# A change to a kernel

A Trainium2 kernel in raw Bass. Each change is traced through the code before it is run; then its result is given, and at the end why.

## The inputs

The reference program's inputs, by name, type and shape:

~~~text
x: float32 [32, 256, 256]
cond_1024: float32 [32, 256]
ctx_1024: float32 [32, 256, 256]
L0_xcond_W_mod: float32 [256, 1536]
L0_xcond_b_mod: float32 [1536]
L0_xcond_W_qkv: float32 [256, 768]
L0_xcond_b_qkv: float32 [768]
L0_xcond_W_proj: float32 [256, 256]
L0_xcond_b_proj: float32 [256]
L0_xcond_W_qc: float32 [256, 256]
L0_xcond_b_qc: float32 [256]
L0_xcond_W_kvc: float32 [256, 512]
L0_xcond_b_kvc: float32 [512]
L0_xcond_W_cproj: float32 [256, 256]
L0_xcond_b_cproj: float32 [256]
L0_xcond_W_mlp1: float32 [256, 1024]
L0_xcond_b_mlp1: float32 [1024]
L0_xcond_W_mlp2: float32 [1024, 256]
L0_xcond_b_mlp2: float32 [256]
~~~

## The kernel

This version passes the check below. Parts that the changes do not touch are left out, as marked.

~~~python
from contextlib import ExitStack
import concourse.bass as bass
from concourse import mybir
F32 = mybir.dt.float32
F16 = mybir.dt.float16
ALU = mybir.AluOpType
ACT = mybir.ActivationFunctionType
AX_X = mybir.AxisListType.X
P = 128
LN_EPS = 1e-6
TILES = 16
SHIFT_UNIT = 64.0
# ... lines 13 to 35 left out
BANK = {
# ... lines 37 to 39 left out
AHEAD = {
# ... lines 41 to 54 left out
    31: {"max_cross": 2, "exp_cross": 8, "k": -1, "k_hi": -1, "r_back_self": 1, "qc_lo": 1, "normc": 4,
        "split_cross": 2, "m_cross": 3, "m_copy_cross": 4, "o_gather_cross": 7, "o_recip_cross": 8,
        "o_norm_cross": 2, "o_hi_cross": 2, "cproj": -4, "x3": -10, "ln3": -9, "norm3": -8, "t3": -8, "t3_hi": -8,
        "t3_lo": -8, "xm": -8, "mlp1_0": -8, "mlp1_1": -8, "mlp1_2": -8, "mlp1_3": -8, "gelu": -8, "g_hi_0": -4,
        "g_hi_1": -4, "g_hi_2": -2, "g_hi_3": -2, "g_lo_0": 2, "g_lo_1": 2, "g_lo_2": 2, "g_lo_3": 1, "mlp2_1": 1,
        "mlp2_2": 3, "mlp2_3": -4, "y": -2, "y_add": -2, "store": -1},
}
# ... lines 62 to 70 stand in the diff
    def __init__(self, n):
        self.n, self.pair, self.u = n, n // 2, n % 2
def moment(step, n):
    lag, half, slot = PLAN[step]
    return ((n + lag) * 2 + half) * TILES + slot - AHEAD.get(n, {}).get(step, 0)
# ... lines 76 to 100 left out
        for bank in set(BANK.values()):
# ... lines 102 to 105 left out
        self.last = max(max(at for _, at in self.steps), max(self.av))
def block_kernel(nc, x, cond, ctx_in, W_mod, b_mod, W_qkv, b_qkv, W_proj, b_proj, W_qc, b_qc, W_kvc, b_kvc,
                 W_cproj, b_cproj, W_mlp1, b_mlp1, W_mlp2, b_mlp2, out):
    NB, T, D = x.shape
    F = W_mlp1.shape[1]
    C, FC = D // P, F // P
    NH = 16
    HD = D // NH
    assert (NB, T, D, HD, C, FC) == (32, 256, 256, 16, 2, 8)
    PAIRS = NH // 2
    KINDS = ("self", "cross")
# ... lines 117 to 120 left out
    with ExitStack() as stack:
# ... lines 122 to 125 left out
        def sem(name):
            return stack.enter_context(nc.semaphore(name))
        def sems(name):
            return [sem(f"{name}_{u}") for u in range(2)]
        max_ps, exp_ps, o_ps, dense_ps = psum("max_ps", 2), psum("exp_ps", 2), psum("o_ps", 1), psum("dense_ps", 3)
# ... lines 131 to 134 left out
        w_hi = {n: sb(f"{n}_hi", [P, *s], F16) for n, s in w_shapes.items()}
        w_lo = {n: sb(f"{n}_lo", [P, *s], F16) for n, s in w_shapes.items()}
        ident = sb("ident", [P, P])
        ident16 = sb("ident16", [P, P], F16)
# ... lines 139 to 141 left out
        cols_a_all = sb("cols_a_all", [P, NB, 6])
# ... lines 143 to 149 left out
        X3 = sb("X3", [P, 2, D])
        Y = sb("Y", [P, 2, D])
# ... lines 152 to 160 left out
        rows_b = sb("rows_b", [P, 2, 2, D])
# ... lines 162 to 164 left out
        V = {k: sb(f"V_{k}", [P, 2, 2, NH, 2 * HD]) for k in KINDS}
# ... lines 166 to 170 left out
        o_sb = {k: sb(f"o_sb_{k}", [P, 2, C * T]) for k in KINDS}
        o_n = {k: sb(f"o_n_{k}", [P, C, T]) for k in KINDS}
        o_d = {k: sb(f"o_d_{k}", [P, 32]) for k in KINDS}
        o_r = {k: sb(f"o_r_{k}", [P, 32]) for k in KINDS}
        o_rb = {k: sb(f"o_rb_{k}", [P, C, T]) for k in KINDS}
        ot = {k: sb(f"ot_{k}", [P, 2, C, T], F16) for k in KINDS}
        G = sb("G", [P, FC, T])
        g_split = sb("g_split", [P, 2, FC, T], F16)
# ... lines 179 to 183 left out
        ready = {n: sem(f"ready_{n}") for n in BANK}
        taken = {n: sem(f"taken_{n}") for n in BANK}
        max_ready = {k: sem(f"max_ready_{k}") for k in KINDS}
        max_taken = {k: sem(f"max_taken_{k}") for k in KINDS}
        exp_ready = {k: sem(f"exp_ready_{k}") for k in KINDS}
        exp_taken = {k: sem(f"exp_taken_{k}") for k in KINDS}
        av_done = {k: sem(f"av_done_{k}") for k in KINDS}
        mh_step = {k: sem(f"mh_step_{k}") for k in KINDS}
        o_copied = {k: sem(f"o_copied_{k}") for k in KINDS}
        o_recip = {k: sem(f"o_recip_{k}") for k in KINDS}
        o_mult = {k: sem(f"o_mult_{k}") for k in KINDS}
        ot_hi, ot_lo = ({k: sem(f"{n}_{k}") for k in KINDS} for n in ("ot_hi", "ot_lo"))
        stats_done, mv_done = ({k: sem(f"{n}_{k}") for k in LN} for n in ("stats", "mv"))
        norm_step = {k: sem(f"norm_step_{k}") for k in LN}
# ... lines 198 to 204 stand in the diff
        mrow_in = {k: sems(f"mrow_{k}") for k in KINDS}
        o_n_in, o_d_in, r_out, o_rb_in = (
            {k: sems(f"{n}_{k}") for k in KINDS} for n in ("o_n_in", "o_d_in", "r_out", "o_rb_in"))
        bias_in, cond_in, late_in = sem("bias_in"), sem("cond_in"), sem("late_in")
        mod_in, mod_rest_in, b_mod_in = sem("mod_in"), sem("mod_rest_in"), sem("b_mod_in")
        w_in = [sem(f"w_in_{i}") for i in range(4)]
        w_hi_done, w_lo_done, mlp2_lo_done = sem("w_hi_done"), sem("w_lo_done"), sem("mlp2_lo_done")
# ... lines 212 to 223 stand in the diff
        def dmas(b, n):
            return (b.pair + 1) * (16 * n)
        def wait_dmas_before(eng, pair_of_sems, b, n):
            if b.n == 0:
                return
            eng.wait_ge(pair_of_sems[1 - b.u], dmas(Batch(b.n - 1), n))
# ... lines 230 to 234 left out
        stage = {"qkv": flat(probs)[:, 0:C * 3 * D], "proj": flat(probs)[:, C * 3 * D:C * 4 * D], "mlp1": flat(G),
                 "kvc": flat(o_sb["self"]), "qc": flat(o_n["self"]), "cproj": flat(o_n["cross"]),
                 "mlp2": g_split[:].rearrange("p s f t -> p (s f t)").bitcast(F32)}
        staged = {n: t.rearrange("p (k n) -> p k n", k=w_shapes[n][0]) for n, t in stage.items()}
        W_ORDER = ("qkv", "mlp1", "kvc", "proj", "qc", "cproj", "mlp2")
        w_wait = {"qkv": (0, 16), "mlp1": (1, 16), "kvc": (2, 64), "proj": (2, 64), "qc": (2, 64), "cproj": (2, 64),
                  "mlp2": (3, 16)}
# ... lines 242 to 248 stand in the diff
        PLAIN_COLS = {"qkv": slice(2 * D, 3 * D), "qc": None, "kvc": slice(D, 2 * D)}
        def w_parts(name, w):
            parts = []
# ... lines 252 to 262 left out
        MOD = room[0:NB, 0:6 * D]
        b_mod_rows = flat(probs)[0:NB, C * 4 * D:C * 4 * D + 6 * D]
        room2 = k_stack["cross"][:].rearrange("p u a b -> p (u a b)").bitcast(F32)
        cnd, cexp, cden, crec = (room2[0:NB, i * D:(i + 1) * D] for i in range(4))
        csil, v_bias = room2[0:NB, 4 * D:5 * D], room2[0:NB, 5 * D:6 * D]
        wm = V["self"][:].rearrange("p u t h d -> p (u t h d)")
        wm2 = V["cross"][:].rearrange("p u t h d -> p (u t h d)")
# ... lines 270 to 272 left out
        cT = sb("cT", [P, C, NB])
        shT = sb("shT", [P, 2, 4, NB], F16)
# ... lines 275 to 277 left out
        b_qk_col = sb("b_qk_col", [P, 2 * C])
        b_m1_col = sb("b_m1_col", [P, FC])
        b_kvc_col = sb("b_kvc_col", [P, 2 * C])
        def three(eng, dst, a_hi, a_lo, b_hi, b_lo, first=True, last=True):
            eng.matmul(dst, a_hi, b_hi, start=first, stop=False)
            eng.matmul(dst, a_hi, b_lo, start=False, stop=False)
            return eng.matmul(dst, a_lo, b_hi, start=False, stop=last)
# ... lines 285 to 287 left out
        def _(sp):
# ... lines 289 to 322 left out
            def sp_wait(s, value):
                if value > 0:
                    sp.wait_ge(s, value)
# ... lines 326 to 339 left out
            def do_stack(b, n):
# ... lines 341 to 346 left out
                for sign, parts in ((1, (1, 2) if n[0] == "q" else (0, 1)), (0, (0,) if n[0] == "q" else (2,))):
                    sp_wait(hi_done[n] if sign else taken[n], b.n + 1)
                    stack_of = (q_stack if n[0] == "q" else k_stack)[kind]
                    for part in parts:
                        for ab in range(2):
                            at = 64 * ab + HD * part
                            nc.sync.dma_start(stack_of[at:at + HD, b.u], split[n][64 * ab:64 * ab + 64, sign]
                                              ).then_inc(stacked[n][b.u], 16)
            def mrow(b, kind):
                sp_wait(taken[f"m_{kind}"], b.n + 1)
# ... lines 357 to 362 stand in the diff
                    sp.wait_ge(w_lo_done, w_turn("qc" if kind == "self" else "cproj"))
                sp_wait(o_copied[kind], b.n * 4 + 4)
                nc.sync.dma_start(o_d[kind][:], o_sb[kind][1:P:32].rearrange("p g (a e) -> p (g a) e", e=32)
                                  ).then_inc(o_d_in[kind][b.u], 16)
                sp_wait(ot_lo[kind], b.n)
                for g in range(2):
                    nc.sync.dma_start(o_n[kind][64 * g:64 * g + 64], o_sb[kind][0:P:2, g]
                                      ).then_inc(o_n_in[kind][b.u], 16)
# ... lines 371 to 374 left out
            def r_fetch(b, kind):
                sp_wait(r_out[kind][b.u], dmas(b, 1))
                sp_wait(o_mult[kind], b.n)
                for g in range(2):
                    rows = r_dram[kind][b.u, :, g]
                    (j_step, j_n), (e_step, e_n) = [tuple(v) for v in rows.ap]
                    nc.sync.dma_start(o_rb[kind][64 * g:64 * g + 64],
# ... lines 382 to 387 stand in the diff
            def at(slot, due):
                if due("rows_out"):
                    rows_out()
# ... lines 391 to 405 left out
                for n in split:
                    if (b := due(f"stack_{n}")):
# ... lines 408 to 448 stand in the diff
                    for c in range(C):
                        mm = pe.matmul(exp_ps[0:NB, i], cT[:, c], (wm, wm2)[c][:, (i + 1) * 2 * D:(i + 2) * 2 * D],
                                       start=c == 0, stop=c == C - 1)
                mm.then_inc(pe_set, 1)
            def mod_turn():
                pe.wait_ge(dve_set, dve_value["mod_add"])
                for i in range(2 * C):
                    mm = pe.transpose(o_ps[:, 0, i * NB:(i + 1) * NB], MOD[:, 3 * D + i * P:3 * D + (i + 1) * P],
                                      ident[0:NB, 0:NB])
                mm.then_inc(pe_set, 1)
            def shift():
# ... lines 460 to 476 left out
            def row_c():
# ... lines 478 to 480 left out
                for c in range(C):
                    mm = three(pe, exp_ps[0:NB, 1, 0:D], vcT[:, 0, c], vcT[:, 1, c], w_hi["cproj"][:, c],
                               w_lo["cproj"][:, c], c == 0, c == C - 1)
                mm.then_inc(pe_set, 1)
            def gate():
                pe.wait_ge(dve_set, dve_value["row_v_out"])
                pe.wait_ge(w_lo_done, w_turn("proj"))
                for c in range(C):
                    mm = three(pe, o_ps[0:NB, 0, D:2 * D], vbT[:, 0, c], vbT[:, 1, c], w_hi["proj"][:, c],
                               w_lo["proj"][:, c], c == 0, c == C - 1)
                mm.then_inc(pe_set, 1)
            def tenant(b, unit):
                if (prev := line.tenant_before.get((unit, b.n))):
                    pe.wait_ge(taken[prev[0]], prev[1] + 1)
                return dense_ps[:, BANK[unit]]
            def turn(b, unit, k):
# ... lines 497 to 503 stand in the diff
                mm.then_inc(ready[unit], 1)
            def features_out(b, unit, src, name, col):
                if b.n == 0:
                    pe.wait_ge(w_lo_done, w_turn(name))
                ps = tenant(b, unit)
                for m in range(2):
                    for c in range(C):
                        w = slice(col + m * P, col + (m + 1) * P)
                        mm = three(pe, ps[:, m * T:(m + 1) * T], w_hi[name][:, c, w], w_lo[name][:, c, w],
                                   src[:, 0, c], src[:, 1, c], c == 0, c == C - 1)
                mm.then_inc(ready[unit], 1)
            def tokens_out(b, unit, src, name, col):
                if b.n == 0:
                    pe.wait_ge(w_lo_done, w_turn(name))
                ps = tenant(b, unit)
                for t in range(2):
                    tok = slice(t * P, (t + 1) * P)
                    for c in range(C):
                        mm = three(pe, ps[:, t * D:(t + 1) * D], src[:, 0, c, tok], src[:, 1, c, tok],
                                   w_hi[name][:, c, col:col + D], w_lo[name][:, c, col:col + D], c == 0, c == C - 1)
                mm.then_inc(ready[unit], 1)
            def turn_maxima(b, kind):
                pe.wait_ge(mh_step[kind], b.n * 2 + 2)
                ps = tenant(b, f"m_{kind}")
                for qt in range(2):
                    mm = pe.transpose(ps[:, 0:P].bitcast(F16)[:, qt * P:(qt + 1) * P],
                                      mh_wide[kind][:, 32 * qt:32 * qt + P], ident16[:])
                mm.then_inc(ready[f"m_{kind}"], 1)
            def mlp2_part(b, part):
                t, half = part // 2, part % 2
# ... lines 534 to 546 stand in the diff
                p = t // 2
                if t == 0:
                    for n in (("q", "k") if kind == "self" else ("qc", "kc")):
                        pe.wait_ge(stacked[n][b.u], dmas(b, STACK_DMAS[n]))
                    if kind == "self" and b.n == 0:
                        pe.wait_ge(dve_set, 3)
# ... lines 553 to 556 left out
                for qt in range(2):
                    for ab in range(2):
                        rows = slice(64 * ab, 64 * ab + PART)
                        mm = pe.matmul(max_ps[:, ab, qt * T:(qt + 1) * T], q_stack[kind][rows, b.u, p, qt * P:(qt + 1) * P],
# ... lines 561 to 580 left out
            def values(kind, b, g):
# ... lines 582 to 588 left out
                elif (prev := line.exp_before.get((kind, b.n))):
                    pe.wait_ge(o_copied[prev[0]], prev[1] * 4 + 4)
                for kt in range(2):
                    for j in range(4):
                        tile = 4 * g + j
                        mm = pe.matmul(o_ps[32 * j:32 * j + 32, 0, (g % 2) * T:(g % 2 + 1) * T],
                                       V[kind][:, b.u, kt, 4 * g + j], probs[:, tile % 8, kt * T:(kt + 1) * T],
                                       start=kt == 0, stop=kt == 1, tile_position=(0, 32 * j),
# ... lines 597 to 602 stand in the diff
                    mod_turn()
                if due("shift"):
                    shift()
                if due("row_v"):
                    row_v()
                if due("row_c"):
                    row_c()
# ... lines 610 to 658 left out
        def _(act):
            def split_weight(name):
                s, value = w_wait[name]
                act.wait_ge(w_in[s], value)
                for src, dst, scale in w_parts(name, w_hi[name]):
                    last = nc.scalar.activation(dst, src, ACT.Copy, scale=scale)
                last.then_inc(w_hi_done, 1)
            act.wait_ge(cond_in, 16)
            nc.scalar.activation(cexp, cnd, ACT.Exp, scale=-1.0).then_inc(act_set, 1)
            for n in range(2):
                for a in range(2):
# ... lines 670 to 676 stand in the diff
                wait_count(act, ready[reader], b.n)
                if scales is None:
                    last = nc.scalar.activation(xt[k][:, 0].rearrange("p c t -> p (c t)"), bank(unit), ACT.Copy)
                else:
                    for c in range(C):
                        last = nc.scalar.activation(xt[k][:, 0, c], bank(unit)[:, c * T:(c + 1) * T], ACT.Copy,
                                                    scale=scales[c])
                last.then_inc(hi_done[unit], 1)
            def bank(unit):
                return dense_ps[:, BANK[unit]]
# ... lines 687 to 693 left out
            def keep_values(b, unit, kind):
# ... lines 695 to 698 left out
                nc.scalar.activation(V[kind][:, b.u].rearrange("p t h (e n) -> p (t h) e n", n=2)[:, :, :, 0],
                                     bank(unit).rearrange("p (h e) -> p h e", e=HD), ACT.Copy).then_inc(taken[unit], 1)
            def gelu_hi(b, i):
                act.wait_ge(taken[f"mlp1_{i}"], b.n + 1)
                if i == 0:
                    if b.n == 0:
                        act.wait_ge(mlp2_lo_done, 1)
# ... lines 706 to 712 stand in the diff
                    kind, b, t = e
                    if t % 4 == 0:
                        if t >= 8:
                            act.wait_ge(av_done[kind], b.n * 4 + t // 4 - 1)
                        elif (prev := line.exp_before.get((kind, b.n))):
# ... lines 718 to 722 left out
                if (v := line.av.get(slot)):
                    kind, b, g = v
                    act.wait_ge(av_done[kind], b.n * 4 + g + 1)
                    if g == 0:
                        if kind == "self" and b.n == 0:
                            act.wait_ge(w_lo_done, w_turn("kvc"))
                        wait_dmas_before(act, o_d_in[kind], b, 1)
                        wait_dmas_before(act, o_n_in[kind], b, 2)
# ... lines 731 to 737 stand in the diff
                if (b := due("tc_hi")):
                    turn_hi(b, "tc", "c", None)
                if (b := due("kc_hi")):
                    if b.n == 0:
                        act.wait_ge(dve_set, dve_value["columns"])
# ... lines 743 to 749 left out
                if (b := due("gelu")):
                    nc.scalar.activation(gelu_primer[:], neg_half[:, 0:1], ACT.Gelu_apprx_tanh)
                    wait_count(act, g_lo, b.n * 4)
                    for i in range(4):
                        act.wait_ge(ready[f"mlp1_{i}"], b.n + 1)
                        for m in range(2):
                            f = 2 * i + m
                            last = nc.scalar.activation(G[:, f], bank(f"mlp1_{i}")[:, m * T:(m + 1) * T],
# ... lines 758 to 770 stand in the diff
                if (b := due("v_hi")):
                    keep_values(b, "v", "self")
                if (b := due("t2_hi")):
# ... lines 774 to 778 left out
        def _(dve):
# ... lines 780 to 782 left out
            chain = sem("dve_chain")
            links = [0]
            def then(ins):
                links[0] += 1
                ins.then_inc(chain, 1)
                dve.wait_ge(chain, links[0])
            then(nc.vector.tensor_scalar_add(cden, cexp, 1.0))
            then(nc.vector.reciprocal(crec, cden))
            nc.vector.tensor_tensor(csil, cnd, crec, ALU.mult).then_inc(dve_set, 1)
            dve.wait_ge(pe_set, 1)
            nc.vector.tensor_copy(cT[:].rearrange("p c b -> p (c b)"), dense_ps[:, 0, 0:C * NB]).then_inc(dve_set, 1)
            def split_weight(name):
                dve.wait_ge(w_hi_done, w_turn(name))
                for (src, dst, scale), (_, hi, _) in zip(w_parts(name, w_lo[name]), w_parts(name, w_hi[name])):
# ... lines 797 to 818 stand in the diff
                    part = slice((i + 1) * 2 * D, (i + 2) * 2 * D)
                    last = nc.vector.tensor_tensor(MOD[:, part], exp_ps[0:NB, i], b_mod_rows[:, part], ALU.add)
                last.then_inc(dve_set, 1)
            def shift_split():
                dve.wait_ge(pe_set, pe_value["mod_turn"])
                turned = o_ps[:, 0, 0:4 * NB].rearrange("p (i c b) -> p i c b", i=2, c=C)
                nc.vector.tensor_copy(shT[:, 0, 2:4], turned[:, 0]).then_inc(dve_set, 1)
# ... lines 826 to 829 left out
            def columns():
# ... lines 831 to 855 left out
                nc.vector.tensor_tensor(bc_row, exp_ps[0:NB, 1, 0:D], b_rows["cproj"], ALU.add)
                nc.vector.tensor_tensor(gb_m, MOD[:, 5 * D:6 * D], b_rows["mlp2"], ALU.mult).then_inc(dve_set, 1)
# ... lines 858 to 861 left out
            def bank(unit):
                return dense_ps[:, BANK[unit]]
# ... lines 864 to 883 left out
            def project_lo(b, n, biases):
                dve.wait_ge(hi_done[n], b.n + 1)
                for c in range(C):
                    last = nc.vector.scalar_tensor_tensor(out=split[n][:, 0, c], in0=bank(n)[:, c * T:(c + 1) * T],
# ... lines 888 to 890 left out
            def split_maxima(b, kind):
                wait_count(dve, ready[f"m_{kind}"], b.n)
                dve.wait_ge(max_taken[kind], (b.n + 1) * TILES)
                view = mh[kind].rearrange("p q a s r -> p (q a) s r")
                top = mx[kind][:].rearrange("p q a r -> p (q a) r")
                nc.vector.tensor_scalar_mul(view[:, :, 0], top, -1.0 / SHIFT_UNIT).then_inc(mh_step[kind], 1)
                dve.wait_ge(mh_step[kind], b.n * 2 + 1)
# ... lines 898 to 906 stand in the diff
                    shift_split()
                if due("columns"):
                    columns()
                if due("shift_out"):
                    shift_out()
                if due("row_v_out"):
                    row_v_out()
# ... lines 914 to 925 left out
                if (m := line.max.get(slot)):
                    kind, b, t = m
                    dve.wait_ge(max_ready[kind], b.n * TILES + t + 2)
                    nc.vector.tensor_reduce(mx[kind][:, :, :, t // 2].rearrange("p q a -> p a q"),
                                            max_ps[:].rearrange("p a (q k) -> p a q k", q=2), AX_X, ALU.max
                                            ).then_inc(max_taken[kind], 2)
                if (b := due("ln1")):
# ... lines 933 to 943 stand in the diff
                if (b := due("x3")):
                    dve.wait_ge(ready["cproj"], b.n + 1)
                    dve.wait_ge(xc_done, b.n + 1)
                    wait_count(dve, y_done, b.n)
                    nc.vector.tensor_tensor(X3[:].rearrange("p t d -> p (t d)"), bank("cproj"),
                                            XC[:, b.u].rearrange("p t d -> p (t d)"), ALU.add).then_inc(taken["cproj"], 1)
# ... lines 950 to 958 left out
                if (b := due("x2")):
# ... lines 960 to 962 left out
                    nc.vector.tensor_tensor(X2[:, b.u], bank("proj").rearrange("p (t d) -> p t d", t=2),
                                            rows_a[:, b.u, 0:1].to_broadcast([P, 2, D]), ALU.mult).then_inc(taken["proj"], 1)
                if (b := due("ln2")):
                    dve.wait_ge(x2_done, b.n + 1)
                    statistics(b, "2", X2[:, b.u])
                if (b := due("t1_lo")):
                    turn_lo(b, "t1", "1", [cols_a_all[:, b.n, 4 + c:5 + c] for c in range(C)])
                if (b := due("q_lo")):
# ... lines 971 to 982 stand in the diff
                    project_lo(b, "qc", [cols_c[:, c:c + 1] for c in range(C)])
                if (b := due("lnc")):
                    dve.wait_ge(c_in[b.u], dmas(b, 1))
# ... lines 986 to 988 left out
        def _(pool):
            nc.gpsimd.memset(ident[:], 0.0).then_inc(ident_zero, 1)
            pool.wait_ge(ident_zero, 1)
# ... lines 992 to 998 stand in the diff
            def v_ones_set():
                pool.wait_ge(pe_set, pe_value["mod_rest"])
                for kind in KINDS:
                    last = nc.gpsimd.memset(V[kind][:], 1.0)
                last.then_inc(v_ones, 1)
            def lo_mlp2():
                pool.wait_ge(w_hi_done, len(W_ORDER))
                nc.gpsimd.tensor_tensor(w_lo["mlp2"][:], staged["mlp2"], w_hi["mlp2"][:], ALU.subtract
                                        ).then_inc(mlp2_lo_done, 1)
# ... lines 1008 to 1010 left out
            def normalise(b, k, src):
# ... lines 1012 to 1019 left out
                for t in range(2):
                    last = nc.gpsimd.tensor_scalar(xn[k][:, t], src[:, t], nm[k][:, t:t + 1], rs[k][:, t:t + 1],
                                                   ALU.add, ALU.mult)
                last.then_inc(norm_step[k], 1)
            def at(slot, due):
                if due("v_ones"):
                    v_ones_set()
                if due("lo_mlp2"):
                    lo_mlp2()
# ... lines 1029 to 1035 stand in the diff
                if (b := due("norm1")):
                    normalise(b, "1", X[:, b.u])
                if (b := due("xr")):
                    pool.wait_ge(rows_a_in[b.u], dmas(b, 1))
                    wait_count(pool, x2_done, b.n)
                    nc.gpsimd.tensor_tensor(XR[:], X[:, b.u], rows_a[:, b.u, 1:2].to_broadcast([P, 2, D]), ALU.add
# ... lines 1042 to 1052 left out
                if (b := due("xm")):
                    pool.wait_ge(taken["cproj"], b.n + 1)
                    pool.wait_ge(rows_b_in[b.u], dmas(b, 1))
                    pool.wait_ge(norm_step["3"], b.n * 3 + 3)
                    nc.gpsimd.tensor_tensor(X3[:], X3[:], rows_b[:, b.u, 1:2].to_broadcast([P, 2, D]), ALU.add
# ... lines 1058 to 1069 stand in the diff
                if (b := due("norm2")):
                    normalise(b, "2", X2[:, b.u])
                if (b := due("normc")):
# ... lines 1073 to 1090 left out
~~~

## The check

Each version is built for the chip and then run in the instruction-level simulator with its race detector on. The run must end, and the outputs must be finite and agree with the reference within bounds. A version can fail by a data race, a semaphore race, a deadlock, NaN or inf, wrong values, a read of memory that it has not written, or a refusal by the build. The simulator fills memory that was never written with NaN and refuses most reads of bytes that still belong to an earlier tile. The race detector takes semaphore waits and drains, with what follows from them, as order. Queue order serves between TensorE's matmuls and transposes, except in the row-tile case below; on another engine it does not order a compute instruction's write after an earlier compute instruction's read, whatever the distance. It also counts as data races, when nothing orders them, two engines on one PSUM bank and 32-partition quadrant, reads included; two matmuls from different row tiles of one tiling mode into one bank and quadrant; and two Pool instructions in which different Q7 cores both read or both write the same 16 partitions, the cores being counted from each operand's start partition. A wait on an engine's compute instruction covers its earlier compute instructions. Most reads of SBUF or PSUM bytes last written under another tensor's name are refused, padding included.

## Change 1, to the kernel above

~~~diff
--- before.py
+++ after.py
@@ -62,9 +62,10 @@
 PE_ORDER = ("m_self", "m_cross", "qc", "cproj", "tc", "kc", "t3", "mlp1_0", "mlp1_1", "mlp1_2", "mlp1_3", "vc", "t1",
             "proj", "mlp2", "q", "k", "v", "t2")
 AV_AFTER = 6
-FOLD = {"hi_mlp1": -25, "hi_kvc": -13, "hi_proj": -12, "hi_qc": -12, "hi_cproj": -12, "hi_mlp2": -4,
+FOLD = {"mod_0": -43, "mod_0_out": -43, "mod_0_turn": -42, "mod_0_split": -42, "hi_qkv": -44, "lo_qkv": -41,
+        "q_bias": -30, "q_bias_out": -30, "hi_mlp1": -25, "hi_kvc": -13, "hi_proj": -12, "hi_qc": -12, "hi_cproj": -12, "hi_mlp2": -4,
         "lo_mlp1": -10, "lo_kvc": -9, "lo_proj": -8, "lo_qc": -8, "lo_cproj": -7, "lo_mlp2": 1,
-        "mod_rest": -29, "mod_add": -29, "mod_turn": -25, "shift_split": -23, "columns": -9,
+        "mod_rest": -41, "mod_add": -29, "mod_turn": -25, "shift_split": -23, "columns": -9,
         "shift": -4, "shift_out": -4, "row_v": -3, "row_v_out": -2, "row_c": -3, "row_c_out": -2, "gate": -1, "gate_out": -1,
         "rows_out": 0, "row_back": 1, "k_ones": 33, "v_ones": -25}
 class Batch:
@@ -198,7 +199,7 @@
         hi_done = {n: sem(f"hi_{n}") for n in ("t1", "t2", "tc", "t3", "q", "k", "qc", "kc")}
         g_hi, g_lo = sem("g_hi"), sem("g_lo")
         xr_done, xc_done, xm_done = sem("xr_done"), sem("xc_done"), sem("xm_done")
-        x2_done, y_done = sem("x2_done"), sem("y_done")
+        x2_done, y_done, half_ready = sem("x2_done"), sem("y_done"), sem("half_ready")
         x_in, c_in, stored = sems("x_in"), sems("c_in"), sems("stored")
         rows_a_in, rows_b_in = sems("rows_a_in"), sems("rows_b_in")
         stacked = {n: sems(f"stacked_{n}") for n in split}
@@ -212,12 +213,13 @@
         zeroed, ident_zero, ident_made, v_ones = sem("zeroed"), sem("ident_zero"), sem("ident_made"), sem("v_ones")
         k_ones, rows_stored, bc_in = sem("k_ones"), sem("rows_stored"), sem("bc_in")
         pe_set, dve_set, act_set = sem("pe_set"), sem("dve_set"), sem("act_set")
-        pe_value = {n: i for i, n in enumerate(("mod_rest", "mod_turn", "shift", "row_v", "row_c", "gate"), 5)}
+        pe_value = {n: i for i, n in enumerate(("mod_0", "mod_0_turn", "mod_rest", "q_bias", "mod_turn", "shift", "row_v", "row_c", "gate"), 2)}
         dve_value = {n: i for i, n in enumerate((
-            "mod_add", "shift_hi", "shift_split", "columns", "v_bias", "shift_out", "row_v_hi", "row_v_out", "row_c_out",
-            "gate_out"), 7)}
+            "mod_0_out", "shift_0_hi", "mod_0_split", "q_bias_out", "mod_add", "shift_hi", "shift_split", "columns", "v_bias", "shift_out", "row_v_hi", "row_v_out", "row_c_out",
+            "gate_out"), 3)}
         for order in (tuple(pe_value), tuple(n for n in dve_value if n in FOLD)):
             assert [FOLD[n] for n in order] == sorted(FOLD[n] for n in order)
+        LAST = NB - 1
         QKV_OF = {"q": "self", "k": "self", "qc": "cross", "kc": "cross"}
         STACK_DMAS = {"q": 6, "k": 6, "qc": 6, "kc": 6}
         PART = 3 * HD
@@ -242,7 +244,7 @@
         def w_turn(name):
             return W_ORDER.index(name) + 1
         for part in ("hi", "lo"):
-            order = [FOLD[f"{part}_{n}"] for n in W_ORDER[1:]]
+            order = [FOLD[f"{part}_{n}"] for n in W_ORDER]
             assert order[:-1] == sorted(order[:-1])
         assert FOLD["hi_mlp2"] >= FOLD["hi_cproj"]
         STACKED_COLS = {"qkv": [(0, HD ** -0.5), (D, 1.0)], "qc": [(0, HD ** -0.5)], "kvc": [(0, 1.0)]}
@@ -357,6 +359,16 @@
                 for ab in range(2):
                     nc.sync.dma_start(q_stack[kind][64 * ab + PART:64 * ab + PART + 2, b.u],
                                       mt[kind][16 * ab:16 * ab + 16]).then_inc(mrow_in[kind][b.u], 16)
+            def o_gather_last(b, kind):
+                sp_wait(ot_lo[kind], b.n)
+                sp_wait(o_mult[kind], b.n)
+                for c in range(C):
+                    sp_wait(o_copied[kind], b.n * 4 + 2 * c + 2)
+                    for g in range(2):
+                        nc.sync.dma_start(o_rb[kind][64 * g:64 * g + 64, c], o_sb[kind][1:P:2, g, c * T:(c + 1) * T]
+                                          ).then_inc((o_d_in, o_n_in)[c][kind][b.u], 16)
+                        nc.sync.dma_start(o_n[kind][64 * g:64 * g + 64, c], o_sb[kind][0:P:2, g, c * T:(c + 1) * T]
+                                          ).then_inc((o_d_in, o_n_in)[c][kind][b.u], 16)
             def o_gather(b, kind):
                 sp_wait(o_recip[kind], b.n)
                 if b.n == 0:
@@ -382,6 +394,12 @@
                                       bass.AP(tensor=rows.tensor, offset=rows.offset,
                                               ap=[[j_step, j_n], [0, HD], [e_step, e_n]])).then_inc(o_rb_in[kind][b.u], 16)
             def store(b):
+                if b.n == LAST:
+                    for t in range(2):
+                        sp_wait(y_done, b.n + 1 + t)
+                        nc.sync.dma_start(out[b.n:b.n + 1, t * P:(t + 1) * P].rearrange("a p d -> p (a d)"), Y[:, t]
+                                          ).then_inc(stored[b.u], 16)
+                    return
                 sp_wait(y_done, b.n + 1)
                 nc.sync.dma_start(out[b.n:b.n + 1].rearrange("a (t p) d -> p (a t) d", p=P), Y[:]
                                   ).then_inc(stored[b.u], 16)
@@ -408,41 +426,48 @@
                         do_stack(b, n)
                 for kind in KINDS:
                     if (b := due(f"o_gather_{kind}")):
-                        o_gather(b, kind)
-                    if (b := due(f"r_out_{kind}")):
+                        (o_gather_last if kind == "cross" and b.n == LAST else o_gather)(b, kind)
+                    if (b := due(f"r_out_{kind}")) and not (kind == "cross" and b.n == LAST):
                         r_store(b, kind)
-                    if (b := due(f"r_back_{kind}")):
+                    if (b := due(f"r_back_{kind}")) and not (kind == "cross" and b.n == LAST):
                         r_fetch(b, kind)
                 if (b := due("store")):
                     store(b)
             slots(at)
             for u in range(2):
-                sp.wait_ge(stored[u], 16 * NB // 2)
+                sp.wait_ge(stored[u], 16 * NB // 2 + 16 * (u == LAST % 2))
         @block.tensor
         def _(pe):
-            pe.wait_ge(ident_made, 1)
+            def fill(bank, count):
+                for _ in range(count):
+                    pe.matmul(bank[:, 0:P], ident16[:], ident16[:], start=True, stop=True)
+            pe.wait_ge(ident_made, 2)
+            fill(o_ps[:, 0], 36)
             pe.wait_ge(dve_set, 1)
             for c in range(C):
                 mm = pe.transpose(dense_ps[:, 0, c * NB:(c + 1) * NB], csil[:, c * P:(c + 1) * P], ident[0:NB, 0:NB])
             mm.then_inc(pe_set, 1)
-            pe.wait_ge(dve_set, 2)
-            pe.wait_ge(mod_in, 16 * 2)
-            for c in range(C):
-                mm = pe.matmul(max_ps[0:NB, 0], cT[:, c], (wm, wm2)[c][:, 0:2 * D], start=c == 0, stop=c == C - 1)
-            mm.then_inc(pe_set, 1)
-            pe.wait_ge(dve_set, 3)
-            for i in range(2 * C):
-                mm = pe.transpose(dense_ps[:, 1, i * NB:(i + 1) * NB], MOD[:, i * P:(i + 1) * P], ident[0:NB, 0:NB])
-            mm.then_inc(pe_set, 1)
-            pe.wait_ge(dve_set, 5)
-            pe.wait_ge(w_lo_done, w_turn("qkv"))
             sh = lambda part, lo, c: shT[:, lo, 2 * part + c]
-            for m in range(2 * C):
+            def mod_0():
+                pe.wait_ge(dve_set, 2)
+                pe.wait_ge(mod_in, 16 * 2)
                 for c in range(C):
-                    w = slice(m * P, (m + 1) * P)
-                    mm = three(pe, dense_ps[:, 0, m * NB:(m + 1) * NB], w_hi["qkv"][:, c, w], w_lo["qkv"][:, c, w],
-                               sh(0, 0, c), sh(0, 1, c), c == 0, c == C - 1)
-            mm.then_inc(pe_set, 1)
+                    mm = pe.matmul(max_ps[0:NB, 0], cT[:, c], (wm, wm2)[c][:, 0:2 * D], start=c == 0, stop=c == C - 1)
+                mm.then_inc(pe_set, 1)
+            def mod_0_turn():
+                pe.wait_ge(dve_set, 3)
+                for i in range(2 * C):
+                    mm = pe.transpose(dense_ps[:, 1, i * NB:(i + 1) * NB], MOD[:, i * P:(i + 1) * P], ident[0:NB, 0:NB])
+                mm.then_inc(pe_set, 1)
+            def q_bias():
+                pe.wait_ge(dve_set, 5)
+                pe.wait_ge(w_lo_done, w_turn("qkv"))
+                for m in range(2 * C):
+                    for c in range(C):
+                        w = slice(m * P, (m + 1) * P)
+                        mm = three(pe, dense_ps[:, 0, m * NB:(m + 1) * NB], w_hi["qkv"][:, c, w], w_lo["qkv"][:, c, w],
+                                   sh(0, 0, c), sh(0, 1, c), c == 0, c == C - 1)
+                mm.then_inc(pe_set, 1)
             def mod_rest():
                 pe.wait_ge(mod_rest_in, 16 * 2)
                 for i in range(2):
@@ -497,7 +522,7 @@
                 pe.wait_ge(norm_step[k], b.n * 3 + 3)
                 ps = tenant(b, unit)
                 if unit == "t1" and b.n == 0:
-                    pe.wait_ge(dve_set, 6)
+                    pe.wait_ge(dve_set, 5)
                 for c in range(C):
                     for t in range(2):
                         mm = pe.transpose(ps[:, c * T + t * P:c * T + (t + 1) * P], xn[k][:, t, c * P:(c + 1) * P], ident[:])
@@ -534,13 +559,17 @@
                 if part == 0:
                     if b.n == 0:
                         pe.wait_ge(mlp2_lo_done, 1)
+                    pe.wait_ge(g_lo, b.n * 4 + 2)
+                    tenant(b, "mlp2")
+                if part == 1:
                     pe.wait_ge(g_lo, b.n * 4 + 4)
-                    tenant(b, "mlp2")
                 ps = dense_ps[:, BANK["mlp2"]]
                 tok = slice(t * P, (t + 1) * P)
                 for f in range(half * FC // 2, (half + 1) * FC // 2):
                     mm = three(pe, ps[:, t * D:(t + 1) * D], g_split[:, 0, f, tok], g_split[:, 1, f, tok],
                                w_hi["mlp2"][:, f], w_lo["mlp2"][:, f], f == 0, f == FC - 1)
+                if part == 1 and b.n == LAST:
+                    mm.then_inc(half_ready, 1)
                 if part == 3:
                     mm.then_inc(ready["mlp2"], 1)
             def maxima(kind, b, t):
@@ -597,6 +626,12 @@
                                        skip_group_check=True)
                 mm.then_inc(av_done[kind], 1)
             def at(slot, due):
+                if due("mod_0"):
+                    mod_0()
+                if due("mod_0_turn"):
+                    mod_0_turn()
+                if due("q_bias"):
+                    q_bias()
                 if due("mod_rest"):
                     mod_rest()
                 if due("mod_turn"):
@@ -670,7 +705,6 @@
                     for c in range(C):
                         nc.scalar.dma_start(b_qk_col[64 * a:64 * a + 64, n * C + c:n * C + c + 1], stacked_bias(b_qkv, n * D, a, c)
                                             ).then_inc(bias_in, 16)
-            split_weight("qkv")
             def turn_hi(b, unit, k, scales):
                 act.wait_ge(ready[unit], b.n + 1)
                 reader = {"1": "v", "2": "qc", "c": "vc", "3": "mlp1_3"}[k]
@@ -706,7 +740,7 @@
                     wait_count(act, ready["mlp2"], b.n)
                 nc.scalar.activation(g_split[:, 0, 2 * i:2 * i + 2], G[:, 2 * i:2 * i + 2], ACT.Copy).then_inc(g_hi, 1)
             def at(slot, due):
-                for name in W_ORDER[1:]:
+                for name in W_ORDER:
                     if due(f"hi_{name}"):
                         split_weight(name)
                 if (e := line.exp.get(slot)):
@@ -731,7 +765,7 @@
                     cols = slice((g % 2) * T, (g % 2 + 1) * T)
                     nc.scalar.activation(o_sb[kind][:, g % 2, (g // 2) * T:(g // 2 + 1) * T], o_ps[:, 0, cols], ACT.Copy).then_inc(o_copied[kind], 1)
                 for kind in KINDS:
-                    if (b := due(f"o_hi_{kind}")):
+                    if (b := due(f"o_hi_{kind}")) and not (kind == "cross" and b.n == LAST):
                         act.wait_ge(o_mult[kind], b.n + 1)
                         wait_count(act, ready["proj" if kind == "self" else "cproj"], b.n)
                         nc.scalar.activation(ot[kind][:, 0], o_n[kind][:], ACT.Copy).then_inc(ot_hi[kind], 1)
@@ -758,13 +792,15 @@
                                                         ACT.Gelu_apprx_tanh, bias=cols_b_all[:, b.n, C + f:C + f + 1])
                         last.then_inc(taken[f"mlp1_{i}"], 1)
                 for i in range(4):
-                    if (b := due(f"g_hi_{i}")):
+                    if (b := due(f"g_hi_{i}")) and b.n < LAST - 1:
                         gelu_hi(b, i)
                 if (b := due("t1_hi")):
                     if b.n == 0:
-                        act.wait_ge(dve_set, 6)
+                        act.wait_ge(dve_set, 5)
                     turn_hi(b, "t1", "1", [cols_a_all[:, b.n, 4 + c:5 + c] for c in range(C)])
                 if (b := due("q_hi")):
+                    if b.n == 0:
+                        act.wait_ge(dve_set, 6)
                     project_hi(b, "q", [cols_a_all[:, b.n, c:c + 1] for c in range(C)])
                 if (b := due("k_hi")):
                     project_hi(b, "k", [cols_a_all[:, b.n, C + c:C + c + 1] for c in range(C)])
@@ -797,22 +833,25 @@
                     last = nc.vector.scalar_tensor_tensor(out=dst, in0=src, scalar=scale, in1=hi,
                                                           op0=ALU.mult, op1=ALU.subtract)
                 last.then_inc(w_lo_done, 1)
-            dve.wait_ge(pe_set, 2)
-            dve.wait_ge(b_mod_in, 16)
-            nc.vector.tensor_tensor(MOD[:, 0:2 * D], max_ps[0:NB, 0], b_mod_rows[:, 0:2 * D], ALU.add).then_inc(dve_set, 1)
-            dve.wait_ge(pe_set, 3)
-            turned = dense_ps[:, 1, 0:4 * NB].rearrange("p (i c b) -> p i c b", i=2, c=C)
-            nc.vector.tensor_copy(shT[:, 0, 0:2], turned[:, 0]).then_inc(dve_set, 1)
-            dve.wait_ge(dve_set, 4)
-            nc.vector.tensor_tensor(shT[:, 1, 0:2], turned[:, 0], shT[:, 0, 0:2], ALU.subtract).then_inc(dve_set, 1)
-            nc.vector.tensor_scalar_add(cols_a_all[:, :, 4:6].rearrange("p b c -> p c b"), turned[:, 1], 1.0)
-            split_weight("qkv")
-            dve.wait_ge(bias_in, 16 * 8)
-            then(nc.vector.tensor_scalar_mul(b_qk_col[:, 0:C], b_qk_col[:, 0:C], HD ** -0.5))
-            dve.wait_ge(pe_set, 4)
-            for m in range(2 * C):
-                last = nc.vector.tensor_scalar_add(cols_a_all[:, :, m], dense_ps[:, 0, m * NB:(m + 1) * NB], b_qk_col[:, m:m + 1])
-            last.then_inc(dve_set, 1)
+            def mod_0_out():
+                dve.wait_ge(pe_set, 2)
+                dve.wait_ge(b_mod_in, 16)
+                nc.vector.tensor_tensor(MOD[:, 0:2 * D], max_ps[0:NB, 0], b_mod_rows[:, 0:2 * D], ALU.add).then_inc(dve_set, 1)
+            def mod_0_split():
+                dve.wait_ge(pe_set, 3)
+                turned = dense_ps[:, 1, 0:4 * NB].rearrange("p (i c b) -> p i c b", i=2, c=C)
+                nc.vector.tensor_scalar_add(cols_a_all[:, :, 4:6].rearrange("p b c -> p c b"), turned[:, 1], 1.0)
+                nc.vector.tensor_copy(shT[:, 0, 0:2], turned[:, 0]).then_inc(dve_set, 1)
+                dve.wait_ge(dve_set, 4)
+                nc.vector.tensor_tensor(shT[:, 1, 0:2], turned[:, 0], shT[:, 0, 0:2], ALU.subtract).then_inc(dve_set, 1)
+            def q_bias_out():
+                dve.wait_ge(bias_in, 16 * 8)
+                then(nc.vector.tensor_scalar_mul(b_qk_col[:, 0:C], b_qk_col[:, 0:C], HD ** -0.5))
+                dve.wait_ge(pe_set, pe_value["q_bias"])
+                for m in range(2 * C):
+                    last = nc.vector.tensor_scalar_add(cols_a_all[:, :, m], dense_ps[:, 0, m * NB:(m + 1) * NB],
+                                                       b_qk_col[:, m:m + 1])
+                last.then_inc(dve_set, 1)
             def mod_add():
                 dve.wait_ge(pe_set, pe_value["mod_rest"])
                 for i in range(2):
@@ -898,9 +937,15 @@
                 nc.vector.scalar_tensor_tensor(out=view[:, :, 1], in0=top, scalar=-1.0 / SHIFT_UNIT, in1=view[:, :, 0],
                                                op0=ALU.mult, op1=ALU.subtract).then_inc(mh_step[kind], 1)
             def at(slot, due):
-                for name in W_ORDER[1:-1]:
+                for name in W_ORDER[:-1]:
                     if due(f"lo_{name}"):
                         split_weight(name)
+                if due("mod_0_out"):
+                    mod_0_out()
+                if due("mod_0_split"):
+                    mod_0_split()
+                if due("q_bias_out"):
+                    q_bias_out()
                 if due("mod_add"):
                     mod_add()
                 if due("shift_split"):
@@ -933,11 +978,20 @@
                     dve.wait_ge(x_in[b.u], dmas(b, 1))
                     statistics(b, "1", X[:, b.u])
                 for kind in KINDS:
-                    if (b := due(f"o_recip_{kind}")):
+                    if (b := due(f"o_recip_{kind}")) and kind == "cross" and b.n == LAST:
+                        dve.wait_ge(ready["cproj"], b.n)
+                        for c in range(C):
+                            dve.wait_ge((o_d_in, o_n_in)[c][kind][b.u], b.pair * 16 * (c + 1) + 16 * 4)
+                            then(nc.vector.reciprocal(o_rb[kind][:, c], o_rb[kind][:, c]))
+                            then(nc.vector.tensor_tensor(o_n[kind][:, c], o_n[kind][:, c], o_rb[kind][:, c], ALU.mult))
+                            then(nc.vector.tensor_copy(ot[kind][:, 0, c], o_n[kind][:, c]))
+                            last = nc.vector.tensor_tensor(ot[kind][:, 1, c], o_n[kind][:, c], ot[kind][:, 0, c], ALU.subtract)
+                        last.then_inc(ot_lo[kind], 1)
+                    elif b:
                         dve.wait_ge(o_d_in[kind][b.u], dmas(b, 1))
                         wait_dmas_before(dve, r_out[kind], b, 1)
                         nc.vector.reciprocal(o_r[kind][:], o_d[kind][:]).then_inc(o_recip[kind], 1)
-                    if (b := due(f"o_lo_{kind}")):
+                    if (b := due(f"o_lo_{kind}")) and not (kind == "cross" and b.n == LAST):
                         dve.wait_ge(ot_hi[kind], b.n + 1)
                         nc.vector.tensor_tensor(ot[kind][:, 1], o_n[kind][:], ot[kind][:, 0], ALU.subtract
                                                 ).then_inc(ot_lo[kind], 1)
@@ -971,12 +1025,32 @@
                     project_lo(b, "q", [cols_a_all[:, b.n, c:c + 1] for c in range(C)])
                 if (b := due("k_lo")):
                     project_lo(b, "k", [cols_a_all[:, b.n, C + c:C + c + 1] for c in range(C)])
-                if (b := due("y")):
+                if (b := due("y")) and b.n == LAST:
+                    dve.wait_ge(rows_b_in[b.u], dmas(b, 1))
+                    wait_dmas_before(dve, stored, b, 1)
+                    dve.wait_ge(xm_done, b.n + 1)
+                    for t in range(2):
+                        dve.wait_ge(half_ready if t == 0 else ready["mlp2"], 1 if t == 0 else b.n + 1)
+                        then(nc.vector.tensor_tensor(Y[:, t], bank("mlp2")[:, t * D:(t + 1) * D], rows_b[:, b.u, 0], ALU.mult))
+                        nc.vector.tensor_tensor(Y[:, t], Y[:, t], X3[:, t], ALU.add).then_inc(y_done, 1)
+                elif b:
                     dve.wait_ge(ready["mlp2"], b.n + 1)
                     dve.wait_ge(rows_b_in[b.u], dmas(b, 1))
                     wait_dmas_before(dve, stored, b, 1)
                     nc.vector.tensor_tensor(Y[:], bank("mlp2").rearrange("p (t d) -> p t d", t=2),
                                             rows_b[:, b.u, 0:1].to_broadcast([P, 2, D]), ALU.mult).then_inc(taken["mlp2"], 1)
+                for i in range(4):
+                    if (b := due(f"g_hi_{i}")) and b.n >= LAST - 1:
+                        dve.wait_ge(taken[f"mlp1_{i}"], b.n + 1)
+                        if i == 0:
+                            dve.wait_ge(ready["mlp2"], b.n)
+                            dve.wait_ge(g_hi, b.n * 4)
+                            dve.wait_ge(g_lo, b.n * 4)
+                        nc.vector.tensor_copy(g_split[:, 0, 2 * i:2 * i + 2], G[:, 2 * i:2 * i + 2]).then_inc(g_hi, 1)
+                    if (b := due(f"g_lo_{i}")) and b.n >= LAST - 1:
+                        dve.wait_ge(g_hi, b.n * 4 + i + 1)
+                        nc.vector.tensor_tensor(g_split[:, 1, 2 * i:2 * i + 2], G[:, 2 * i:2 * i + 2],
+                                                g_split[:, 0, 2 * i:2 * i + 2], ALU.subtract).then_inc(g_lo, 1)
                 if (b := due("t2_lo")):
                     turn_lo(b, "t2", "2", None)
                 if (b := due("qc_lo")):
@@ -992,7 +1066,7 @@
             nc.gpsimd.affine_select(out=ident[:], in_=ident[:], compare_op=ALU.not_equal, fill=1.0, base=0,
                                     pattern=[[-1, P]], channel_multiplier=1).then_inc(ident_made, 1)
             pool.wait_ge(ident_made, 1)
-            nc.gpsimd.tensor_copy(ident16[:], ident[:])
+            nc.gpsimd.tensor_copy(ident16[:], ident[:]).then_inc(ident_made, 1)
             nc.gpsimd.memset(neg_half[:], -0.5)
             pool.wait_ge(dve_set, 2)
             nc.gpsimd.memset(k_stack["self"][:], SHIFT_UNIT).then_inc(zeroed, 1)
@@ -1029,7 +1103,7 @@
                 if due("k_ones"):
                     k_ones_set()
                 for kind in KINDS:
-                    if (b := due(f"o_norm_{kind}")):
+                    if (b := due(f"o_norm_{kind}")) and not (kind == "cross" and b.n == LAST):
                         pool.wait_ge(o_n_in[kind][b.u], dmas(b, 2))
                         pool.wait_ge(o_rb_in[kind][b.u], dmas(b, 2))
                         nc.gpsimd.tensor_tensor(o_n[kind][:], o_n[kind][:], o_rb[kind][:], ALU.mult).then_inc(o_mult[kind], 1)
@@ -1058,12 +1132,12 @@
                                             ).then_inc(xm_done, 1)
                 if (b := due("norm3")):
                     normalise(b, "3", X3)
-                if (b := due("y_add")):
+                if (b := due("y_add")) and b.n < LAST:
                     pool.wait_ge(taken["mlp2"], b.n + 1)
                     pool.wait_ge(xm_done, b.n + 1)
                     nc.gpsimd.tensor_tensor(Y[:], Y[:], X3[:], ALU.add).then_inc(y_done, 1)
                 for i in range(4):
-                    if (b := due(f"g_lo_{i}")):
+                    if (b := due(f"g_lo_{i}")) and b.n < LAST - 1:
                         pool.wait_ge(g_hi, b.n * 4 + i + 1)
                         nc.gpsimd.tensor_tensor(g_split[:, 1, 2 * i:2 * i + 2], G[:, 2 * i:2 * i + 2],
                                                 g_split[:, 0, 2 * i:2 * i + 2], ALU.subtract).then_inc(g_lo, 1)
~~~

### Trace

**Step 1. Hunks in order.**
- `FOLD`: adds `mod_0`, `mod_0_out`, `mod_0_turn`, `mod_0_split`, `hi_qkv`, `lo_qkv`, `q_bias`, `q_bias_out`; `mod_rest` goes from -29 to -41.
- Semaphore `half_ready` is added; `pe_value` now starts at 2, `dve_value` at 3; `LAST` = 31.
- Weight order assertion covers `qkv`.
- SP: `o_gather_last` (o_sb to o_rb and o_n), `store` in halves for batch 31, `r_store`/`r_fetch` skipped for cross 31, final `stored` wait.
- PE: 36 fill matmuls on `o_ps`, set-up turned into functions, t1 waits 5, mlp2 waits split, `half_ready` on part 1.
- ACT: qkv split scheduled, cross 31 `o_hi` skipped, `g_hi` skipped for batches 30 and 31, new wait 6 at `q_hi`.
- DVE: set-up functions, cross tail arithmetic, halved `y`, `g_hi`/`g_lo` for 30 and 31.
- Pool: second `ident_made` increment; `o_norm`, `y_add` and `g_lo` restricted.

**Step 2. Numbering of set-up.** PE: mod_0 2, mod_0_turn 3, mod_rest 4, q_bias 5, mod_turn 6. The slots -43, -42, -41, -30, -25 are sorted, and the first transposes give 1. DVE: 3, 4, 5, q_bias_out 6, mod_add 7; slots -43, -42, -30, -29 are sorted. The hi order -44, -25, -13, -12, -12, -12 and the lo order -41, -10, -9, -8, -8, -7 meet the assertion. `mod_0_out` waits `pe_set` 2 and PE's next turn waits `dve_set` 3, so no cycle is visible. The range walked by `slots` is left out.

**Step 3. Fill matmuls.** Is `ident16` written? PE waits `ident_made` 2; Pool gives 1 on `affine_select`, waits for it, and gives 2 on the copy. The first wait cannot be met by the copy, which is issued behind it. The output is 128 fp32 columns of `o_ps`, with `start=True`, and later writers of `o_ps` are PE matmuls and transposes with their own start. Closed by `pe.wait_ge(ident_made, 2)`.

**Step 4. t1 wait lowered to 5.** ACT's t1 scales read `cols_a_all[..., 4:6]`. That write now stands before the increment to 4, and a wait for 5 covers it. The bias columns 0:4 are written before 6, and `q_hi` waits 6. Whether t1 or q shares bank 0 with `q_bias` rests on `BANK` and `PLAN`, both left out.

**Step 5. mod_rest earlier.** It writes `exp_ps` and reads cT and wm. `v_ones_set` waits `pe_value["mod_rest"]` = 4, attached to the last matmul, so the V memset follows the reads, mod_0's included.

**Step 6. Cross gather, batch 31.** u = 1, pair = 15. After 15 batches `o_d_in[1]` is 240 and `o_n_in[1]` is 480. The new code adds 4 × 16 to each. DVE waits 15·16·1+64 = 304 and 15·16·2+64 = 544; both are exact. For c = 0 SP waits `o_copied` 126, meaning g 0 and 1, which are the copies with `g // 2 == 0`; for c = 1 it waits 128. Odd rows hold the denominator for every head element, since V's odd columns are ones, so `1:P:2` pairs with `0:P:2`. Reuse of o_n is held by `ot_lo` 31 (which follows `ot_hi` 31), o_rb by `o_mult` 31, ot by `ready["cproj"]` 31. The in-place chain is closed with `then(...)`. PE's own wait before cproj is left out; if it named `ot_hi` 32 it would hang.

**Step 7. g_hi and g_lo on DVE for 30 and 31.** At batch 30 the first copy waits `g_hi` 120, `g_lo` 120 and `ready["mlp2"]` 30, so earlier ACT and Pool increments are in. Now `g_lo_i` waits `g_hi` on the same queue that produces it. Could lo be issued before hi? Within a slot, hi precedes lo. Across slots the batch 31 offsets are -4 for `g_hi_0` and 2 for `g_lo_0`, so the base distance must be at least 6, or equal slots after shift. `PLAN` is left out, so this stays undecided.

**Step 8. y_done.** Batch 30 leaves it at 31, and DVE has waited `y_done` 31 before `x3` of batch 31. DVE then gives 32 and 33, and SP waits 32 and 33. `stored[1]` gets 15·16+32 = 272, and the final wait is 256+16 = 272. Y reuse waits `stored[0]` 256. X3 is covered by `xm_done` 32.

**Step 9. mlp2 in halves, batch 31.** Parts: 0 is (t 0, half 0), 1 is (t 0, half 1), 2 is (t 1, half 0), 3 is (t 1, half 1). Part 0 reads f 0..3, which needs `g_lo` +2; part 1 reads f 4..7, which needs +4. Those counts are right.

`half_ready` is raised by part 1's last matmul. DVE then runs `nc.vector.tensor_tensor(Y[:, t], bank("mlp2")[:, t * D:(t + 1) * D], ...)` for t = 0, having waited only `half_ready` 1.

Where do parts 2 and 3 write? The destination is `ps[:, t * D:(t + 1) * D]` with `ps = dense_ps[:, BANK["mlp2"]]`. Columns 0:256 and 256:512 in fp32 are bytes 0..1023 and 1024..2047, one 2 KiB bank, on all 128 partitions. The PSUM page of the Trainium skill says that a TensorE write and a VectorE read on one bank and quadrant collide even at disjoint columns.

Does anything order them? PE waits only under `part == 0` and `part == 1`; part 3 goes on without any signal from the DVE read. DVE takes `ready["mlp2"]` 32 only at t = 1, after the t = 0 read has been issued. The waits on `rows_b_in`, `stored` and `xm_done` do not come from part 3; `xm_done` 32 precedes norm3 and so mlp1 of this batch. Batch 31 is last, so no later batch supplies an order.

Could part 3 precede part 1? Part 3 carries `ready["mlp2"]` as the last unit and has offset -4, later than base, while part 1 has offset 1, earlier. Part 1 also holds the `g_lo` +4 wait that part 3 needs for f 4..7. So part 3 follows part 1, and its 12 matmuls are unordered with the DVE read.

**Step 10. Second half of y.** At t = 1 DVE waits `ready["mlp2"]` 32, all four parts, so that read is clean. Only the t = 0 read is exposed. Its values would come out right in a simulator, since the columns differ, so wrong values are not the first symptom.

**Step 11. Weighing.** The hidden slots leave a possible hang (step 7 or `ot_hi`) and a possible bank 0 overlap, neither of which is shown. The fault on printed lines is the read of the mlp2 bank after `half_ready` while parts 2 and 3 write the same bank and quadrants. It holds on every schedule in which part 1 precedes part 3. The forecast is that the race detector reports a PSUM bank conflict between TensorE and VectorE in batch 31.

Verdict before the run: it fails with a data race (chance of passing: 6 in 100).

### Result

The version failed with a data race.

~~~text
PsumBankConflict: PSUM bank conflict (core 0): DVE READ(dense_ps) and the earlier PE WRITE(dense_ps) both use PSUM bank 6, partitions 0-31, and nothing orders them: the earlier instruction is PE instruction #13068 and engine DVE is only synchronized with PE instructions through #13048.
Prior Instruction I-18584 :  PE Matmult out=[dt.float32@dense_ps_set+768:[[1536, 128], [1, 256]]] in=[dt.float16@mlp2_lo_set+1536:[[2048, 128], [1, 256]], dt.float16@g_split_set+1664:[[4096, 128], [1, 128]]] start_tensor_calc=False stop_tensor_calc=False tile_size=(128, 128) tile_position=(0, 0) 
Current Instruction I-26600 : DVE TensorTensor wait:S[half_ready]>=1 out=[dt.float32@Y_set:[[512, 128], [1, 256]]] in=[dt.float32@dense_ps_set+512:[[1536, 128], [1, 256]], dt.float32@rows_b_set+512:[[1024, 128], [1, 256]]] op=AluOpType.mult  update:S[dve_chain]++1
~~~

## Trying a fix

Step 9 found it: PE #13068, `dense_ps_set+768`, is part 3 at f 6; DVE, synchronised only through #13048 by `half_ready`, reads `+512`, same bank 6. The halves need separate banks; `o_ps`, free after cross 31, keeps the overlap that waiting for `ready["mlp2"]` would lose.

~~~diff
--- before.py
+++ after.py
@@ -564,5 +564,5 @@
                 if part == 1:
                     pe.wait_ge(g_lo, b.n * 4 + 4)
-                ps = dense_ps[:, BANK["mlp2"]]
+                ps = o_ps[:, 0] if t == 1 and b.n == LAST else dense_ps[:, BANK["mlp2"]]
                 tok = slice(t * P, (t + 1) * P)
                 for f in range(half * FC // 2, (half + 1) * FC // 2):
@@ -1032,5 +1032,6 @@
                     for t in range(2):
                         dve.wait_ge(half_ready if t == 0 else ready["mlp2"], 1 if t == 0 else b.n + 1)
-                        then(nc.vector.tensor_tensor(Y[:, t], bank("mlp2")[:, t * D:(t + 1) * D], rows_b[:, b.u, 0], ALU.mult))
+                        half = bank("mlp2") if t == 0 else o_ps[:, 0]
+                        then(nc.vector.tensor_tensor(Y[:, t], half[:, t * D:(t + 1) * D], rows_b[:, b.u, 0], ALU.mult))
                         nc.vector.tensor_tensor(Y[:, t], Y[:, t], X3[:, t], ALU.add).then_inc(y_done, 1)
                 elif b:
~~~

Parts 2 and 3 now write `o_ps`, while DVE reads bank 6. ACT's last `o_ps` copies reach PE through `o_copied` 128, the gather DMAs, DVE's wait for 544 and `g_lo` 126. DVE reads `o_ps` after `ready["mlp2"]` 32. No count or space changes. Left-out lines could still hide a later `o_ps` user, and the store in halves or final values could show a second fault; a pass is likelier. Chance of passing: 85 in 100.

The patched version passed the check.

The run confirms that the conflict is gone and no second fault showed; the patched version was not run on a chip. It is a cure: while DVE reads the first half, the two engines now use different banks, no wait is added, and the store in halves and its overlap stay. That `o_ps` is free after cross 31 rests partly on left-out lines, such as PE's wait before cproj; the run reports no conflict there.

## Why change 1 failed

The PSUM page of the Trainium skill decides it: two engines on one bank and quadrant collide even at disjoint columns. Before the change, as still for earlier batches, the read waited for `ready["mlp2"]`, raised by part 3. By that page a chip is harmed too if the accesses overlap in time: `PSUM_COLLISION`, and mostly wrong data for the reader.

The trace in hindsight. The forecast was right, and step 9 decided it. One remark in step 9 is false: `xm_done` 32 does not precede norm3, since `xm` waits `norm_step["3"]` at `b.n * 3 + 3`, which norm3's last instruction raises. The conclusion there stands, because none of the waits printed before `xm` comes from part 3. Steps 2, 4, 6 and 7 left doubts that rest on left-out lines: the slot range, `BANK` and `PLAN`, PE's wait before cproj, and the order of `g_hi` and `g_lo`. The patched version keeps all of that code and passed, so in the simulator none of these is a hang or a reported conflict.

To carry over. When a semaphore raised midway lets another engine read the finished half of a matmul output, check whether the remaining matmuls write the same PSUM bank and quadrant. Disjoint columns do not separate the two engines.
